# A change to a kernel

A Trainium2 kernel in raw Bass. Each change is traced through the code before it is run; then its result is given, and at the end why.

## The kernel

This version passes the check below. Parts that the changes do not touch are left out, as marked.

~~~python
from contextlib import ExitStack
import numpy as np
import concourse.bass as bass
from concourse import mybir
F32 = mybir.dt.float32
F32R = mybir.dt.float32r
BF16 = mybir.dt.bfloat16
U32 = mybir.dt.uint32
ALU = mybir.AluOpType
ACT = mybir.ActivationFunctionType
AX = mybir.AxisListType
P = 128
# ... lines 13 to 16 left out
E, HID = 8, 256
# ... lines 18 to 51 left out
def attention(nc, a, x2_dram):
    ctx = ExitStack()
    with ctx:
# ... lines 55 to 351 left out
        def _(act):
            act.sem_inc(exp_done.sem, 2)
            act.sem_inc(outs_read.sem, 2)
            def hi_part(sec, n, dst, src, scale=1.0, bias=None):
                act.wait_ge(work_ready.sem, sec(work_ready, n + 1))
                if bias is not None:
                    ins = act.activation(dst, src, ACT.Identity, bias=bias, scale=1.0)
                elif scale != 1.0:
                    ins = act.mul(dst, src, scale)
# ... lines 361 to 386 left out
            def batch(i, last):
# ... lines 388 to 390 left out
                hi_part(attend, 0, max_hi[:], work_bank(attend, 0)[0:HC, :], scale=-1.0)
# ... lines 392 to 394 left out
                for h in range(H):
                    if h == M1_STEP:
                        hi_part(attend, 4, max_hi[:], work_bank(attend, 4)[0:HC, :], scale=-1.0)
# ... lines 398 to 412 left out
                hi_part(cross, 4, xmax[0:H, :], work_bank(cross, 4)[0:H, :], scale=-1.0)
# ... lines 414 to 425 left out
        def _(dve):
# ... lines 427 to 446 left out
            def lo_part(sec, k, dst, src, hi, scale=1.0, bias=None):
# ... lines 448 to 451 left out
                elif scale != 1.0:
                    ins = dve.scalar_tensor_tensor(out=dst, in0=src, scalar=scale, in1=hi.bitcast(F32),
# ... lines 454 to 473 left out
            def maxima(sec, h):
                for t in range(NQ):
# ... lines 476 to 479 left out
                    dve.tensor_tensor_reduce(out=scratch[:, n % 2, 0:w], in0=scores[n % 2][:, 0:w],
                                             in1=row_mask[:, T - w:T], scale=1.0, scalar=LOWEST,
                                             op0=ALU.add, op1=ALU.max,
                                             accum_out=row_max[:, t, h:h + 1]).then_inc(scores_read.sem, 1)
            def normalise(sec, g):
# ... lines 485 to 495 left out
            def batch(i, last):
# ... lines 497 to 512 left out
                lo_part(attend, 0, max_lo[:], work_bank(attend, 0)[0:HC, :], max_hi[:], scale=-1.0)
# ... lines 514 to 522 left out
                for step in range(H + 2):
                    for h in PASS1_AT.get(step, ()):
                        maxima(attend, h)
                    if step == M1_STEP:
                        lo_part(attend, 3, max_lo[:], work_bank(attend, 4)[0:HC, :], max_hi[:], scale=-1.0)
                    if step % GH == 1 and step > 1:
                        normalise(attend, step // GH - 1)
# ... lines 530 to 548 left out
                lo_part(cross, 4, xmax[32:32 + H, :], work_bank(cross, 4)[0:H, :], xmax[0:H, :], scale=-1.0)
                for g in range(NG):
                    normalise(cross, g)
# ... lines 552 to 568 left out
        def _(pe):
# ... lines 570 to 583 left out
            def feat(c, s=slice(None)):
                return feat_hi[:, c, s], feat_lo[:, c, s]
            def weight(n, c, s=slice(None)):
                return w_hi[n][:, c, s], w_lo[n][:, c, s]
            def by_features(sec, n, w, m):
                out = fill(sec, n)
                passes(out[:], [(weight(w, c, slice(m * P, (m + 1) * P)), feat(c)) for c in range(NC)])\
                    .then_inc(work_ready.sem, 1)
            def by_tokens(sec, n, w, u):
                out = fill(sec, n)
                for t in (2 * u, 2 * u + 1):
                    ins = passes(out[:, D * (t % 2):D * (t % 2 + 1)],
                                 [(feat(c, slice(t * P, (t + 1) * P)), weight(w, c)) for c in range(NC)])
# ... lines 597 to 645 left out
                for c in range(NC):
                    turn(sec, 9 + c, P, lambda t: o_tok[:, t, c * P:(c + 1) * P])
                pe.wait_ge(work_free.sem, sec(work_free, 11))
                for u in range(2):
                    by_tokens(sec, 11 + u, w, u)
            def batch(i, last):
                project, attend, cross = (Section(s, i, last) for s in ("project", "attend", "cross"))
                start = Section("start", i)
                side = [] if last else project_steps(project)
                pe.wait_ge(stack_loaded[0].sem, start(stack_loaded[0], 0))
                for h in range(HC):
                    rows(attend, h)
                    if h and side:
                        side.pop(0)()
                for step in side:
                    step()
                turn_maxima(attend, 0, NQ * HC, 0, HC)
                pe.wait_ge(ctx_split.sem, attend(ctx_split, 1))
                for m in range(NC):
                    out = fill(attend, 1 + m)
                    passes(out[:, 0:M], [(weight("xk", c, slice(m * P, (m + 1) * P)),
                                          (ctx_hi[:, c, 0:M], ctx_lo[:, c, 0:M])) for c in range(2)])\
                        .then_inc(work_ready.sem, 1)
                out = fill(attend, 3)
                passes(out[:, 0:D], [((ctx_hi[:, c, :], ctx_lo[:, c, :]), weight("xv", c))
                                     for c in range(2)]).then_inc(work_ready.sem, 1)
                pe.wait_ge(stack_loaded[1].sem, start(stack_loaded[1], 0))
                for step in range(H + 2):
                    for h in PASS1_AT.get(step, ()):
                        rows(attend, h)
                    if step == M1_STEP:
                        turn_maxima(attend, 4, NQ * H, HC, H)
                    if step % HC == 0 and step < H:
                        pe.wait_ge(max_loaded[step // HC].sem, attend(max_loaded[step // HC], 32))
                    if step == 1:
                        pe.wait_ge(v_ready.sem, start(v_ready, 0))
                    for k in range(3):
                        if step < H:
                            columns(attend, step, k)
                        if 1 <= step <= H:
                            weigh(attend, step - 1, k)
                    if step % GH == 1 and step > 1:
                        turn_outs(attend, step // GH - 1)
                finish(attend, "p")
                norm_turn(cross)
                pe.wait_ge(work_free.sem, cross(work_free, 2))
                for m in range(NC):
                    by_features(cross, 2 + m, "xq", m)
                pe.wait_ge(work_free.sem, cross(work_free, 4))
                pe.wait_ge(heads_ready.sem, attend(heads_ready, 1))
                for n in range(2 * NQ):
                    t, c = n // 2, n % 2
                    pe.wait_ge(scores_read.sem, cross(scores_read, n - 1))
                    pe.matmul(scores[n % 2][:], qk[0][:, c, t * P:(t + 1) * P], xk_hi_heads[:, c, :],
                              start=True, stop=True).then_inc(scores_ready.sem, 1)
                turn_maxima(cross, 4, 2 * NQ, 0, H)
                pe.wait_ge(work_free.sem, cross(work_free, 5))
                for p in range(H // 2 + 1):
                    if p < H // 2:
                        pe.wait_ge(exp_done.sem, cross(exp_done, p - 1))
                        c, s = p // GH, slice((p % GH) * P, (p % GH + 1) * P)
                        passes(scores_t[p % 2][:], [((xk_hi_heads[:, c, s], xk_lo_heads[:, c, s]),
                                                     (qk[0][:, c, :], qk[1][:, c, :]))], stop=False)
                        pe.matmul(scores_t[p % 2][:], pick_max[:, p, :], xmax[:], start=False, stop=True)\
                          .then_inc(scores_t_ready.sem, 1)
                    if p:
                        n, g = p - 1, (p - 1) // 2
                        pe.wait_ge(exp_done.sem, cross(exp_done, n + 1))
                        if n % 2 == 0:
                            pe.wait_ge(outs_read.sem, cross(outs_read, g - 1))
                        base = 2 * VW * (n % 2)
                        pe.matmul(outs[g % 2][base:base + 2 * VW, :], xv_ones[:, n, :],
                                  probs[(3 * H + n) % NP_TILES][:], start=True, stop=True,
                                  tile_position=(0, base)).then_inc(probs_used.sem, 1)
                    if p >= 4 and p % 2 == 0:
                        turn_outs(cross, p // 2 - 2)
                turn_outs(cross, NG - 1)
                finish(cross, "xo")
            for step in project_steps(Section("project")):
                step()
# ... lines 726 to 732 stand in the diff
REGION = TOKENS + P
SLOT_TILES = -(-(PAIRS // P + E - 1) // UNROLL) * UNROLL
PAD_TILES = SLOT_TILES - PAIRS // P
RQ = 8
assert PAD_TILES == E == RQ
RG = TOKENS // (RQ * P)
class Flow:
    def __init__(self, sem, first=0, per=1):
        self.sem, self.first, self.per = sem, first, per
    def at(self, u, n):
        return self.per * u + (self.first + self.per * n)
def run_pipeline(engine, units, stages):
    for s in range(2 * UNROLL):
        for lag, stage in stages:
            if s >= lag:
                stage(s - lag, (s - lag) % UNROLL)
    with engine.Fori(2, units // UNROLL) as i:
        for s in range(UNROLL):
            for lag, stage in stages:
                stage(UNROLL * i + (s - lag), (s - lag) % UNROLL)
    for s in range(max(lag for lag, _ in stages)):
        for lag, stage in stages:
            if s < lag:
                stage(units + s - lag, (s - lag) % UNROLL)
def mixture(nc, a, x2_dram, out):
    ctx = ExitStack()
    with ctx:
        def sb(name, shape, dt=F32, into=ctx):
            return into.enter_context(nc.sbuf_tensor(name, shape, dt))
        up_hi = sb("up_hi", [P, NE, NC, 2 * HID], F32R)
        up_lo = sb("up_lo", [P, NE, NC, 2 * HID], F32R)
        down_hi = sb("down_hi", [P, NE, HID // P, D], F32R)
        down_lo = sb("down_lo", [P, NE, HID // P, D], F32R)
        eye = sb("f_eye", [P, P])
        where = sb("where", [P, 2, SLOT_TILES], U32)
        regions = nc.dram_tensor("regions", (E * REGION + PAD_TILES * P, ROW), F32, kind="Internal").ap()
        shares = nc.dram_tensor("shares", (PAIRS + 2 * PAD_TILES * P, D), F32, kind="Internal").ap()
        weights = (up_hi, up_lo, down_hi, down_lo)
        route(nc, a, x2_dram, weights, eye, where, regions)
        swiglu(nc, weights, eye, where=where, regions=regions, shares=shares)
        swiglu(nc, weights, eye, x2_dram=x2_dram, shares=shares, out=out)
def route(nc, a, x2_dram, weights, eye, where, regions):
    up_hi, up_lo, down_hi, down_lo = weights
    ctx = ExitStack()
    with ctx:
        def sb(name, shape, dt=F32):
            return ctx.enter_context(nc.sbuf_tensor(name, shape, dt))
        def bank(name):
            return ctx.enter_context(nc.psum_tensor(name, [P, 512], F32))
        def sem(name):
            return ctx.enter_context(nc.semaphore(name))
        router = sb("router", [P, NC, E])
        expert_bias = sb("expert_bias", [P, E])
        expert_no = sb("expert_no", [P, E])
        region_start = sb("region_start", [P, E + 1])
        before = sb("before", [P, P])
        before_bf = sb("before_bf", [P, P], BF16)
        ones_bf = sb("ones_bf", [P, P], BF16)
        up_to = sb("up_to", [P, E, E])
        tile_no = sb("tile_no", [P, SLOT_TILES])
        tile_start = sb("tile_start", [P, TOKENS // P])
        pad_dest = sb("pad_dest", [P, 2, RQ])
        part_no = sb("part_no", [P, 1])
        power = sb("f_power", [P, RQ])
        raw_up = sb("raw_up", [P, NC, 2 * HID])
        raw_down = sb("raw_down", [P, HID // P, D])
        x_in = sb("f_x_in", [P, RQ, D])
        stats = sb("f_stats", [P, RQ, 6])
        mean_var = sb("f_mean_var", [P, RQ, 2])
        rstd = sb("f_rstd", [P, RQ])
        rows = [sb(f"rows{n}", [P, 2, RQ, ROW]) for n in range(2)]
        dest = [sb(f"dest{n}", [P, 2, RQ]) for n in range(2)]
        feat = sb("f_feat", [P, NC, RQ * P])
        logits = sb("logits", [P, RQ, E])
        top_logit = sb("top_logit", [P, RQ])
        weight_sum = sb("weight_sum", [P, RQ])
        weight = sb("weight", [P, RQ, E])
        biased = sb("biased", [P, RQ, E])
        top = sb("top", [P, RQ, 8])
        top_at = sb("top_at", [P, RQ, 8], U32)
# ... lines 813 to 865 left out
        def _(sp):
# ... lines 867 to 872 left out
            assert len(consts) == 12
# ... lines 874 to 893 left out
        def _(pool):
# ... lines 895 to 902 left out
            for g in range(RG):
# ... lines 904 to 911 left out
                for j in range(2 * RQ):
                    pool.indirect_dma_start(
                        regions, bass.IndirectOffsetOnAxis(slot_no[g % 2][:, j:j + 1], 0),
                        rows[g % 2][:, j // RQ, j % RQ, :], None).then_inc(scattered[g % 2].sem, 16)
            pool.wait_ge(pads_ready, 1)
            for e in range(E):
                pool.indirect_dma_start(regions, bass.IndirectOffsetOnAxis(pad_no[:, e:e + 1], 0),
# ... lines 919 to 940 left out
        def _(dve):
# ... lines 942 to 944 left out
            for g in range(RG):
# ... lines 946 to 1012 left out
                assert steps[0] == dve_step.per, steps
# ... lines 1014 to 1049 left out
            dve.tensor_copy(where[:, 0, :], tile_row[:])
            step(dve.tensor_copy(where[:, 1, :], tile_expert[:]))
# ... lines 1052 to 1060 left out
                    for u in range(2):
                        for t in range(4):
                            ins = pe.transpose(turned[2 * c + u][:, t * P:(t + 1) * P],
                                               rows[g % 2][:, 0, 4 * u + t, c * P:(c + 1) * P], eye[:])
                        ins.then_inc(turned_ready.sem, 1)
                pe.wait_ge(feat_ready.sem, 4 * (g + 1))
                for q in range(RQ):
                    for c in range(NC):
                        ins = pe.matmul(logit_bank[:, E * q:E * (q + 1)], feat[:, c, q * P:(q + 1) * P],
                                        router[:, c, :], start=c == 0, stop=c == NC - 1)
                ins.then_inc(logits_ready.sem, 1)
                pe.wait_ge(chosen_ready.sem, chosen_ready.at(g, 1))
                flat = chosen_bf[:].rearrange("p q e -> p (q e)")
                pe.matmul(rank_bank[:, 0:RQ * E], before_bf[:], flat, start=True, stop=False)
                for d in range(1, RQ):
                    pe.matmul(rank_bank[:, E * d:E * RQ], ones_bf[:], flat[:, 0:E * (RQ - d)],
                              start=False, stop=d == RQ - 1)
                for q in range(RQ):
                    ins = pe.matmul(rank_bank[:, RQ * E:(RQ + 1) * E], ones_bf[:], flat[:, E * q:E * (q + 1)],
                                    start=q == 0, stop=q == RQ - 1)
                ins.then_inc(ranks_ready.sem, 1)
def swiglu(nc, weights, eye, where=None, regions=None, shares=None, x2_dram=None, out=None):
    shared = x2_dram is not None
    name = "s_" if shared else "e_"
    up_hi, up_lo, down_hi, down_lo = weights
    units = TOKENS // P if shared else SLOT_TILES
    ctx = ExitStack()
    with ctx:
        def sb(n, shape, dt=F32):
            return ctx.enter_context(nc.sbuf_tensor(name + n, shape, dt))
        def bank(n):
            return ctx.enter_context(nc.psum_tensor(name + n, [P, 512], F32))
        def sem(n):
            return ctx.enter_context(nc.semaphore(name + n))
        rows = [sb(f"rows{n}", [P, ROW]) for n in range(UNROLL)]
        x_hi = [sb(f"x_hi{n}", [P, D], F32R) for n in range(2)]
        x_lo = [sb(f"x_lo{n}", [P, D], F32R) for n in range(2)]
        tanh = [sb(f"tanh{n}", [P, HID]) for n in range(2)]
        gated = [sb(f"gated{n}", [P, HID]) for n in range(2)]
        hidden = [sb(f"hidden{n}", [P, HID]) for n in range(2)]
        hid_hi = [sb(f"hid_hi{n}", [P, HID], F32R) for n in range(2)]
        hid_lo = [sb(f"hid_lo{n}", [P, HID], F32R) for n in range(2)]
        y = [sb(f"y{n}", [P, D]) for n in range(UNROLL)]
        turned_x = [bank(f"turned_x{n}") for n in range(2)]
        ups = [bank(f"ups{n}") for n in range(2)]
        turned = [bank(f"turned{n}") for n in range(2)]
        downs = [bank(f"downs{n}") for n in range(2)]
        loaded = [sem(f"loaded{n}") for n in range(UNROLL)]
        stored = [sem(f"stored{n}") for n in range(UNROLL)]
        turned_x_ready = Flow(sem("turned_x_ready"))
        x_hi_done = Flow(sem("x_hi_done"))
        x_ready = Flow(sem("x_ready"), 2)
        ups_ready = Flow(sem("ups_ready"), 2)
        tanh_done = Flow(sem("tanh_done"))
        gated_ready = Flow(sem("gated_ready"))
        ups_free = Flow(sem("ups_free"), UNROLL)
        turned_ready = Flow(sem("turned_ready"))
        hid_hi_done = Flow(sem("hid_hi_done"))
        hid_ready = Flow(sem("hid_ready"), 2)
        downs_ready = Flow(sem("downs_ready"), 2)
        y_ready = Flow(sem("y_ready"), UNROLL)
        pool_pause, pause = sem("pool_pause"), sem("pause")
        if shared:
            x_norm = [sb(f"x_norm{n}", [P, D]) for n in range(2)]
            share = [[sb(f"share{k}{n}", [P, D]) for n in range(UNROLL)] for k in range(2)]
            total = [sb(f"total{n}", [P, D]) for n in range(UNROLL)]
            stats = [sb(f"stats{n}", [P, 6]) for n in range(2)]
            mean_var = [sb(f"mean_var{n}", [P, 2]) for n in range(2)]
            rstd = [sb(f"rstd{n}", [P, 1]) for n in range(2)]
            power = sb("power", [P, 1])
            share_loaded = [[sem(f"share{k}_loaded{n}") for n in range(UNROLL)] for k in range(2)]
            stats_ready = Flow(sem("stats_ready"))
            var_ready = Flow(sem("var_ready"))
            eps_added = Flow(sem("eps_added"))
            rstd_ready = Flow(sem("rstd_ready"))
            norm_ready = Flow(sem("norm_ready"))
            share_step = Flow(sem("share_step"))
            shares_added = Flow(sem("shares_added"))
        else:
            place = [sb(f"place{n}", [P, 1], U32) for n in range(UNROLL)]
# ... lines 1141 to 1148 stand in the diff
        block = ctx.enter_context(nc.Block())
        @block.sync
        def _(sp):
            if shared:
                x2t = x2_dram.rearrange("b t d -> (b t) d")
                outt = out.rearrange("b t d -> (b t) d")
                def load(u, r):
                    if not isinstance(u, int) or u >= UNROLL:
                        sp.wait_ge(norm_ready.sem, norm_ready.at(u, 1 - UNROLL))
                        sp.wait_ge(shares_added.sem, shares_added.at(u, 1 - UNROLL))
                    sp.dma_start(rows[r][:, 0:D], x2t[bass.ds(P * u, P), :]).then_inc(loaded[r], 16)
                    for k in range(2):
                        sp.dma_start(share[k][r][:], shares[bass.ds(P * u + k * TOKENS, P), :])\
                          .then_inc(share_loaded[k][r], 16)
# ... lines 1163 to 1169 stand in the diff
                with sp.Fori(0, units // UNROLL) as i:
                    for r in range(UNROLL):
                        u = UNROLL * i + r
                        sp.wait_ge(ups_free.sem, ups_free.at(u, 1 - UNROLL))
                        sp.wait_ge(place_ready.sem, place_ready.at(u, 1 - UNROLL))
                        row = sp.value_load(where[0:1, 0, bass.ds(u, 1)], min_val=0,
                                            max_val=E * REGION + (PAD_TILES - 1) * P)
                        sp.dma_start(rows[r][:], regions[bass.ds(row, P), :]).then_inc(loaded[r], 16)
        @block.gpsimd
        def _(pool):
            if shared:
                pool.memset(power[:], -0.5)
                def rstd_of(u, r):
                    s = r % 2
                    pool.wait_ge(var_ready.sem, var_ready.at(u, 1))
                    pool.sem_inc(pool_pause, 1)
                    pool.tensor_scalar(rstd[s][:], mean_var[s][:, 1:2], EPS, None, ALU.add)\
                        .then_inc(eps_added.sem, 1)
                    pool.wait_ge(eps_added.sem, eps_added.at(u, 1))
                    pool.tensor_tensor(rstd[s][:], rstd[s][:], power[:], ALU.pow).then_inc(rstd_ready.sem, 1)
                def add_shares(u, r):
                    for k in range(2):
                        pool.wait_ge(share_loaded[k][r], times(u, r))
                    if not isinstance(u, int) or u >= UNROLL:
                        pool.wait_ge(y_ready.sem, y_ready.at(u, 1 - UNROLL))
                    pool.tensor_tensor(total[r][:], share[0][r][:], share[1][r][:], ALU.add)\
                        .then_inc(share_step.sem, 1)
                    pool.wait_ge(share_step.sem, share_step.at(u, 1))
                    pool.tensor_tensor(total[r][:], total[r][:], rows[r][:, 0:D], ALU.add)\
                        .then_inc(shares_added.sem, 1)
                run_pipeline(pool, units, ((0, rstd_of), (1, add_shares)))
            else:
                pool.sem_inc(place_ready.sem, UNROLL)
                def read_place(u, r):
                    pool.wait_ge(loaded[r], times(u, r))
                    wait_stored(pool, u, r)
                    pool.sem_inc(pool_pause, 1)
                    pool.tensor_copy(place[r][:], rows[r][:, D + 1:D + 2]).then_inc(place_ready.sem, 1)
                def scatter(u, r):
                    pool.wait_ge(place_ready.sem, place_ready.at(u, 1))
                    pool.wait_ge(y_ready.sem, y_ready.at(u, 1))
# ... lines 1211 to 1217 stand in the diff
        @block.scalar
        def _(act):
            def x_part(u, r):
                s = r % 2
                act.wait_ge(turned_x_ready.sem, turned_x_ready.at(u, 1))
                act.wait_ge(ups_ready.sem, ups_ready.at(u, -1))
                act.copy(x_hi[s][:], turned_x[s][:, 0:D]).then_inc(x_hi_done.sem, 1)
            def tanh_part(u, r):
                s = r % 2
                act.wait_ge(ups_ready.sem, ups_ready.at(u, 1))
                act.activation(tanh[s][:], ups[s][:, 0:HID], ACT.Tanh, scale=0.5).then_inc(tanh_done.sem, 1)
            def hidden_part(u, r):
                s = r % 2
                act.wait_ge(turned_ready.sem, turned_ready.at(u, 1))
                act.wait_ge(downs_ready.sem, downs_ready.at(u, -1))
                act.copy(hid_hi[s][:], turned[s][:, 0:HID]).then_inc(hid_hi_done.sem, 1)
            def output(u, r):
# ... lines 1235 to 1242 stand in the diff
            dve.sem_inc(ups_free.sem, UNROLL)
            dve.sem_inc(hid_ready.sem, 2)
            dve.sem_inc(y_ready.sem, UNROLL)
            def normalise(u, r):
                s = r % 2
                dve.wait_ge(loaded[r], times(u, r))
                dve.bn_stats(stats[s][:], rows[r][:, 0:D]).then_inc(stats_ready.sem, 1)
                dve.wait_ge(stats_ready.sem, stats_ready.at(u, 1))
                dve.sem_inc(pause, 1)
                dve.bn_aggr(mean_var[s][:], stats[s][:]).then_inc(var_ready.sem, 1)
            def scale(u, r):
                s = r % 2
                dve.wait_ge(rstd_ready.sem, rstd_ready.at(u, 1))
                dve.tensor_scalar(x_norm[s][:], rows[r][:, 0:D], mean_var[s][:, 0:1], rstd[s][:, 0:1],
                                  ALU.subtract, ALU.mult).then_inc(norm_ready.sem, 1)
            def x_part(u, r):
                s = r % 2
                dve.wait_ge(x_hi_done.sem, x_hi_done.at(u, 1))
                dve.tensor_tensor(x_lo[s][:], turned_x[s][:, 0:D], x_hi[s][:].bitcast(F32),
                                  ALU.subtract).then_inc(x_ready.sem, 1)
            def gate(u, r):
                s = r % 2
                dve.wait_ge(tanh_done.sem, tanh_done.at(u, 1))
                dve.scalar_tensor_tensor(out=gated[s][:], in0=tanh[s][:], scalar=1.0, in1=ups[s][:, 0:HID],
                                         op0=ALU.add, op1=ALU.mult).then_inc(gated_ready.sem, 1)
                dve.wait_ge(gated_ready.sem, gated_ready.at(u, 1))
                dve.scalar_tensor_tensor(out=hidden[s][:], in0=gated[s][:],
                                         scalar=0.5 if shared else rows[r][:, D:D + 1],
                                         in1=ups[s][:, HID:2 * HID], op0=ALU.mult, op1=ALU.mult)\
                    .then_inc(ups_free.sem, 1)
            def hidden_part(u, r):
                s = r % 2
                dve.wait_ge(hid_hi_done.sem, hid_hi_done.at(u, 1))
                dve.tensor_tensor(hid_lo[s][:], turned[s][:, 0:HID], hid_hi[s][:].bitcast(F32),
                                  ALU.subtract).then_inc(hid_ready.sem, 1)
            def output(u, r):
                dve.wait_ge(downs_ready.sem, downs_ready.at(u, 1))
                dve.wait_ge(shares_added.sem, shares_added.at(u, 1))
# ... lines 1281 to 1290 stand in the diff
            pe.sem_inc(downs_ready.sem, 2)
            def passes(bank_part, pairs):
                todo = [(w, x) for (wh, wl), (xh, xl) in pairs for w, x in ((wh, xh), (wl, xh), (wh, xl))]
# ... lines 1294 to 1303 stand in the diff
                s = r % 2
                if shared:
                    pe.wait_ge(norm_ready.sem, norm_ready.at(u, 1))
                else:
                    pe.wait_ge(loaded[r], times(u, r))
                pe.wait_ge(x_ready.sem, x_ready.at(u, -1))
                src = x_norm[s] if shared else rows[r]
                for c in range(NC):
# ... lines 1312 to 1319 stand in the diff
                                    (of(up_hi, e, c), of(up_lo, e, c))) for c in range(NC)])\
                    .then_inc(ups_ready.sem, 1)
            def turn_hidden(u, r):
                s = r % 2
                pe.wait_ge(ups_free.sem, ups_free.at(u, 1))
                pe.wait_ge(hid_ready.sem, hid_ready.at(u, -1))
                for c in range(HID // P):
# ... lines 1327 to 1340 stand in the diff
    bias = -(slopes[:, None] * np.arange(T, dtype=np.float32)[None, :]).astype(np.float32)
    hi = (bias.view(np.uint32) & np.uint32(0xFFFFF000)).view(np.float32)
    alibi = np.stack([hi, bias - hi]).reshape(2, H // 2, NQ, D)
    k = np.arange(P)
    tri = np.where(k[:, None] > k[None, :], MASKED, 0.0).astype(np.float32)
    row_mask = np.zeros((P, T), np.float32)
    row_mask[:, T - P:] = tri.T
    head_mask = np.repeat((k[:, None] // DH == np.arange(HC)[None, :])[:, :, None], M, 2)
    pick = np.zeros((2 * 32, H // 2, P), np.float32)
    for h in range(H):
        for r in (h, 32 + h):
            pick[r, h // 2, M * (h % 2):M * (h % 2 + 1)] = 1.0
    return {"eye": np.eye(P, dtype=np.float32), "tri": tri, "row_mask": row_mask,
            "head_mask": head_mask.astype(np.float32), "pick_max": pick.reshape(2 * 32, NQ, D),
            "alibi": alibi, **routing_tables()}
def routing_tables():
    p = np.arange(P)
    rows = {"expert_no": np.arange(E), "region_start": np.arange(E + 1) * REGION,
            "up_to": (np.arange(E)[None, :] <= np.arange(E)[:, None]).astype(int),
            "tile_no": np.arange(SLOT_TILES), "tile_start": np.arange(TOKENS // P) * P}
    tables = {n: np.broadcast_to(v, (P,) + v.shape) for n, v in rows.items()}
    k, q = np.arange(2)[None, :, None], np.arange(RQ)[None, None, :]
    tables["dest"] = k * TOKENS + q * P + p[:, None, None]
    tables["pad_dest"] = PAIRS + (k * RQ + q) * P + p[:, None, None]
    tables["part_no"] = p[:, None]
    tables["before"] = p[:, None] < p[None, :]
    return {n: v.astype(np.float32) for n, v in tables.items()}
def layouts(v):
    kv = v["L0_xattn_Wkv"].reshape(H, 2, DH, DC)
    bkv = v["L0_xattn_bkv"].reshape(H, 2, DH)
    ups = [np.concatenate([w1, w3], -1) for w1, w3 in zip(v["L0_ffn_w1"], v["L0_ffn_w3"])]
    ups.append(np.concatenate([v["L0_ffn_sw1"], v["L0_ffn_sw3"]], -1))
    d = {"x": v["x"], "ctx": v["ctx_768"].transpose(0, 2, 1),
         "w_xk": kv[:, 0].reshape(D, DC).T, "w_xv": kv[:, 1].reshape(D, DC).T,
         "w_xq": v["L0_xattn_Wq"].T, "w_xo": v["L0_xattn_Wo"].T, "w_p": v["L0_attn_Wp"].T,
         "xq_bias": v["L0_xattn_bq"].reshape(NC, P).T, "xk_bias": bkv[:, 0].reshape(NC, P).T,
         "xv_bias": np.broadcast_to(bkv[:, 1].reshape(1, D), (P, D)),
         "xo_bias": np.broadcast_to(v["L0_xattn_bo"], (P, D)),
         "w_up": np.stack(ups),
         "w_down": np.concatenate([v["L0_ffn_w2"], v["L0_ffn_sw2"][None]], 0),
         "router_w": v["L0_ffn_router_w"],
         "expert_bias": np.broadcast_to(v["L0_ffn_expert_bias"], (P, E))}
    for n in "qkv":
        d["w_" + n] = v["L0_attn_W" + n].T
        d["a_" + n] = v["L0_attn_A" + n].T
        d["b_" + n] = v["L0_attn_B" + n]
    return d
def kernel(**inputs):
    import concourse.bacc as bacc
    from concourse.bass_utils import run_bass_kernel_spmd
    nc = bacc.Bacc("TRN2", target_bir_lowering=False, num_devices=1)
    arrays, aps = {}, {}
    host = {**layouts({k: np.asarray(v) for k, v in inputs.items()}), **constants()}
    for name, value in host.items():
        arrays["in_" + name] = np.ascontiguousarray(value)
        aps[name] = nc.dram_tensor("in_" + name, value.shape, F32, kind="ExternalInput").ap()
    out = nc.dram_tensor("out", (B, T, D), F32, kind="ExternalOutput").ap()
    x2 = nc.dram_tensor("x2", (B, T, D), F32, kind="Internal").ap()
    attention(nc, aps, x2)
    mixture(nc, aps, x2, out)
    r = run_bass_kernel_spmd(nc, [arrays], core_ids=[0])
    return r.results[0]["out"]
~~~

## The check

Each version is built for the chip and then run in the instruction-level simulator with its race detector on. The run must end, and the outputs must be finite and agree with the reference within bounds. A version can fail by a data race, a semaphore race, a deadlock, NaN or inf, wrong values, a read of memory that it has not written, or a refusal by the build. The simulator fills memory that was never written with NaN and refuses most reads of bytes that still belong to an earlier tile. The race detector takes semaphore waits and drains, with what follows from them, as order. Queue order serves between TensorE's matmuls and transposes, except in the row-tile case below; on another engine it does not order a compute instruction's write after an earlier compute instruction's read, whatever the distance. It also counts as data races, when nothing orders them, two engines on one PSUM bank and 32-partition quadrant, reads included; two matmuls from different row tiles of one tiling mode into one bank and quadrant; and two Pool instructions in which different Q7 cores both read or both write the same 16 partitions, the cores being counted from each operand's start partition. A wait on an engine's compute instruction covers its earlier compute instructions. Most reads of SBUF or PSUM bytes last written under another tensor's name are refused, padding included.

## Change 1, to the kernel above

~~~diff
--- before.py
+++ after.py
@@ -726,7 +726,7 @@
             with pe.Fori(0, B - 1) as i:
                 batch(i, False)
             batch(B - 1, True)
-UNROLL = 4
+UNROLL = 8
 ROW = D + 2
 TOKENS = B * T
 PAIRS = 2 * TOKENS
@@ -1141,8 +1141,8 @@
             place_ready = Flow(sem("place_ready"), UNROLL)
             share_step = place_ready
         def times(u, r):
-            return 4 * u + (16 - 4 * r)
-        assert 16 == 4 * UNROLL
+            return 16 // UNROLL * u + (16 - 16 // UNROLL * r)
+        assert 16 % UNROLL == 0
         def wait_stored(engine, u, r):
             if not isinstance(u, int) or u >= UNROLL:
                 engine.wait_ge(stored[r], times(u, r) - 16)
@@ -1163,7 +1163,7 @@
                 def store(u, r):
                     sp.wait_ge(y_ready.sem, y_ready.at(u, 1))
                     sp.dma_start(outt[bass.ds(P * u, P), :], y[r][:]).then_inc(stored[r], 16)
-                run_pipeline(sp, units, ((0, load), (6, store)))
+                run_pipeline(sp, units, ((0, load), (7, store)))
                 for r in range(UNROLL):
                     sp.wait_ge(stored[r], 16 * (units // UNROLL))
             else:
@@ -1211,7 +1211,7 @@
                     pool.sem_inc(pool_pause, 1)
                     pool.indirect_dma_start(shares, bass.IndirectOffsetOnAxis(place[r][:, 0:1], 0),
                                             y[r][:], None).then_inc(stored[r], 16)
-                run_pipeline(pool, units, ((0, read_place), (3, scatter)))
+                run_pipeline(pool, units, ((4, scatter), (0, read_place)))
                 for n in range(UNROLL):
                     pool.wait_ge(stored[n], 16 * (units // UNROLL))
         lag = 1 if shared else 0
@@ -1235,8 +1235,10 @@
                 act.wait_ge(downs_ready.sem, downs_ready.at(u, 1))
                 wait_stored(act, u, r)
                 act.copy(y[r][:], downs[r % 2][:, 0:D]).then_inc(y_ready.sem, 1)
-            stages = ((lag, x_part), (lag + 1, tanh_part), (lag + 2, hidden_part))
-            run_pipeline(act, units, stages if shared else stages + ((lag + 3, output),))
+            if shared:
+                run_pipeline(act, units, ((4, hidden_part), (1, x_part), (2, tanh_part)))
+            else:
+                run_pipeline(act, units, ((3, hidden_part), (0, x_part), (4, output), (1, tanh_part)))
         @block.vector
         def _(dve):
             dve.sem_inc(x_ready.sem, 2)
@@ -1281,10 +1283,11 @@
                 wait_stored(dve, u, r)
                 dve.tensor_tensor(y[r][:], downs[r % 2][:, 0:D], total[r][:], ALU.add)\
                     .then_inc(y_ready.sem, 1)
-            stages = ((lag, x_part), (lag + 1, gate), (lag + 2, hidden_part))
             if shared:
-                stages = ((1, scale), (0, normalise)) + stages + ((lag + 3, output),)
-            run_pipeline(dve, units, stages)
+                run_pipeline(dve, units, ((1, scale), (4, hidden_part), (1, x_part), (5, output),
+                                          (0, normalise), (2, gate)))
+            else:
+                run_pipeline(dve, units, ((3, hidden_part), (0, x_part), (1, gate)))
         @block.tensor
         def _(pe):
             pe.sem_inc(ups_ready.sem, 2)
@@ -1294,10 +1297,12 @@
                 for j, (w, x) in enumerate(todo):
                     ins = pe.matmul(bank_part, w, x, start=j == 0, stop=j == len(todo) - 1)
                 return ins
-            def expert(u):
-                if shared:
-                    return slice(E, E + 1)
-                return bass.ds(pe.value_load(where[0:1, 1, bass.ds(u, 1)], min_val=0, max_val=E - 1), 1)
+            expert = {"up": slice(E, E + 1), "down": slice(E, E + 1)}
+            def load_expert(use):
+                def stage(u, r):
+                    expert[use] = bass.ds(pe.value_load(where[0:1, 1, bass.ds(u, 1)],
+                                                        min_val=0, max_val=E - 1), 1)
+                return stage
             def of(w, e, c):
                 return w[:, e, c, :].rearrange("p o n -> p (o n)")
             def turn_x(u, r):
@@ -1312,8 +1317,7 @@
                     ins = pe.transpose(turned_x[s][:, c * P:(c + 1) * P], src[:, c * P:(c + 1) * P], eye[:])
                 ins.then_inc(turned_x_ready.sem, 1)
             def up(u, r):
-                s = r % 2
-                e = expert(u)
+                s, e = r % 2, expert["up"]
                 pe.wait_ge(x_ready.sem, x_ready.at(u, 1))
                 pe.wait_ge(ups_free.sem, ups_free.at(u, -1))
                 passes(ups[s][:], [((x_hi[s][:, c * P:(c + 1) * P], x_lo[s][:, c * P:(c + 1) * P]),
@@ -1327,14 +1331,16 @@
                     ins = pe.transpose(turned[s][:, c * P:(c + 1) * P], hidden[s][:, c * P:(c + 1) * P], eye[:])
                 ins.then_inc(turned_ready.sem, 1)
             def down(u, r):
-                s = r % 2
-                e = expert(u)
+                s, e = r % 2, expert["down"]
                 pe.wait_ge(hid_ready.sem, hid_ready.at(u, 1))
                 pe.wait_ge(y_ready.sem, y_ready.at(u, -1))
                 passes(downs[s][:, 0:D], [((hid_hi[s][:, c * P:(c + 1) * P], hid_lo[s][:, c * P:(c + 1) * P]),
                                            (of(down_hi, e, c), of(down_lo, e, c))) for c in range(HID // P)])\
                     .then_inc(downs_ready.sem, 1)
-            run_pipeline(pe, units, ((lag, turn_x), (lag + 1, up), (lag + 2, turn_hidden), (lag + 3, down)))
+            stages = ((lag + 3, turn_hidden), (lag, turn_x), (lag + 4, down), (lag + 1, up))
+            if not shared:
+                stages = ((1, load_expert("up")), (4, load_expert("down"))) + stages
+            run_pipeline(pe, units, stages)
 def constants():
     start = 2.0 ** (-2.0 ** (-(np.log2(H) - 3)))
     slopes = np.array([start * start ** i for i in range(H)], np.float32)
~~~

### Trace

1. Hunks, in order.
 - `UNROLL = 8`: sizes `rows`, `y`, `share`, `total`, `place`, the semaphores `loaded`, `stored`, `share_loaded`, the `first` of `ups_free`, `y_ready`, `place_ready`, `SLOT_TILES`, and the `run_pipeline` trips.
 - `times`: threshold formula for `loaded`, `stored`, `share_loaded`.
 - SP `store` lag 6 to 7.
 - Pool: `scatter` lag 4, placed before `read_place`.
 - Scalar: new order, `hidden_part` one step later (shared 4, expert 3), expert `output` 4.
 - Vector: same delay; shared `output` lag 5; new order.
 - Tensor: `expert` becomes a dict filled by `load_expert` stages; `turn_hidden` lag+3, `down` lag+4, new order.

2. Sizes. `by_features` fills a 512-column bank over all tokens, so T=512 and NQ=4; NC=2, D=256. `RG = TOKENS // (RQ * P)` suggests TOKENS/P is a multiple of 8, so PAIRS/P is a multiple of 16. SLOT_TILES = ceil((n+7)/8)*8 = n+8, so `assert PAD_TILES == E == RQ` holds. The prologue covers 16 units and the loop starts at group 2; shared units = 4B, so for the loop to have a trip B must be at least 6. The line giving B is left out.

3. Space. Weights: 2*36864 + 2*18432 = 110592 bytes. Shared pass: rows 8256, x_hi/x_lo 4096, tanh/gated/hidden 6144, hid 4096, y 8192, x_norm 2048, share 16384, total 8192, about 57.4 KB. The sum is near 169 KB against about 208 KiB. PSUM keeps eight banks. Semaphores in the pass are roughly 50. Nothing is over a limit.

4. Thresholds. u=3, r=3: 6+16-6 = 16. u=11, r=3: 22+10 = 32. In the loop with s<lag, s-lag = r-8, so 2(8i+r-8)+16-2r = 16i, the count for group i-1. `wait_stored` asks 16 less, the previous store of that slot. The final `16 * (units // UNROLL)` matches one store per group. The counts agree.

5. `run_pipeline`: prologue s=0..15, loop i from 2 with u=16+s-lag, epilogue units+s-lag. With lag 7, store gets 0..8, then 9 onward, then units-7..units-1. No unit is skipped.

6. Shared deadlock question. At step t, PE runs turn_hidden(t-4), turn_x(t-1), down(t-5), up(t-2). Vector runs scale(t-1), hidden(t-4), x(t-1), output(t-5), normalise(t), gate(t-2). Scalar runs hidden(t-4), x(t-1), tanh(t-2).
 turn_hidden(t-4) needs gate(t-4), Vector step t-2, and hidden(t-6), step t-2. turn_x needs scale(t-1), first in Vector's step. down needs hidden(t-5), step t-1, and output(t-7), step t-2. up needs x(t-2), step t-1, and gate(t-4). Vector's output(t-5) needs down(t-5), which waits on nothing later in Vector's order. gate(t-2) needs tanh, after up(t-2), whose needs are met.
 SP's load(t) follows store(t-8), needing output(t-8) at Vector step t-3. No cycle appears; step 0 and the epilogue use the same order with stages missing.

7. Expert deadlock question. PE: loads, turn_hidden(t-3), turn_x(t), down(t-4), up(t-1). Scalar: hidden(t-3), x(t), output(t-4), tanh(t-1). Vector: hidden(t-3), x(t), gate(t-1). Pool: scatter(t-4) then read_place(t).
 scatter(t-4) blocks read_place(t). Who needs place(t)? SP load(t+8), through `place_ready.at(u, 1 - UNROLL)`, and scatter(t) four steps later. y(t-4) needs only down(t-4) and stored(t-12), from Pool step t-8. SP's load(t) needs gate(t-8) and place(t-8). All earlier, so it proceeds.

8. `hidden[s]`: gate(u) overwrites what PE's turn_hidden(u-2) reads, and gate itself waits only `tanh_done` and `gated_ready`. Does delaying `hidden_part` open a race? Shared: hidden_part(u-2) runs at step u+2, as does gate(u), and is listed second against last. Expert: both at step u+1, hidden_part first. Its `hid_hi_done` wait follows Scalar's `turned_ready` wait, so the transpose is complete. The new order is exactly what keeps this closed.

9. Other two-slot buffers.
 - `gated`, `tanh`: tanh(u) follows `ups_ready`(u), and up(u) waited `ups_free.at(u, -1)`, value u+7 with 8 initial, so gate(u-2) is complete.
 - `x_hi`: Scalar waits `ups_ready.at(u, -1)`, up(u-2). `x_lo` follows through `x_hi_done`.
 - `turned_x`: `x_ready.at(u, -1)`. `turned`: `hid_ready.at(u, -1)`. `hid_hi`/`hid_lo`: `downs_ready.at(u, -1)`.
 - `downs`: `y_ready.at(u, -1)`, value u+7, output(u-2).
 Each PSUM bank has a single role, so readers and writers meet only through these waits.

10. `x_norm[s]`: scale(u) runs at step u+1; x_part(u-2) ran at step u-1 and waited `x_hi_done`, hence PE's read. `stats`: scale(u-2), at step u-1, waited `rstd_ready`, which follows bn_aggr(u-2). `mean_var`: the wait on bn_stats(u) covers scale(u-2) ahead of it. `rstd`: Pool waits `var_ready`(u), after scale(u-2). These hold.

11. Eight-slot buffers. Shared `rows`/`share`: load waits norm and shares_added of u-8. `total`: `y_ready.at(u, 1 - UNROLL)`, output(u-8). Pool reads `rows` in add_shares(t-1) after waiting var_ready(t), whose chain includes `loaded` for t-1. Expert `rows`: gate(u-8) done implies PE's and Vector's reads; place_ready covers Pool. `place` and `y`: `wait_stored` for u-8.

12. `load_expert`: lags 1 and 4 equal those of `up` and `down` in the expert pass (lag=0), and come first in each step, so each register value is made and used in the same step, epilogue included. `where` was written in the previous section. In the shared pass the dict keeps `slice(E, E + 1)`. No stale value.

13. Register pressure: the loop bodies double, with eight `value_load`s on SP and sixteen on PE. Values live only a step; the Trainium skill does not say a limit, and no printed line refuses it.

14. Weighing: no fault was found. The riskiest access is gate's write to `hidden[s]`, closed by `hidden_part` standing earlier in the step with `dve.wait_ge(hid_hi_done.sem, hid_hi_done.at(u, 1))`. The residue is the unseen B and register allocation. The forecast is a pass.

Verdict before the run: it passes the check (chance of passing: 83 in 100).

### Result

The version passed the check.

## Why change 1 passed

A near version deadlocked:

~~~text
DeadlockException: Deadlock detected!
simulate(): machine quiescent with 8 timeline(s) still parked — deadlock:
  Core 0: PL waits for an instruction of its own.
  The program has branches, so an instruction said to be still to come may never run.
  Core 0: PL is stuck at I-5876 (EventSemaphore, just before kernel.py:1207): e_stored0 (Sem171) is 0 and must be >= 16. PL I-5883 (DMACopy, kernel.py:1212) would add 16, but comes 4 instructions after this wait, on the same engine; 2 more instructions would add to it.
[cut]
~~~

From that version to this one:

~~~diff
--- before.py
+++ after.py
@@ -727,5 +727,5 @@
                 batch(i, False)
             batch(B - 1, True)
-UNROLL = 4
+UNROLL = 8
 ROW = D + 2
 TOKENS = B * T
@@ -1142,6 +1142,6 @@
             share_step = place_ready
         def times(u, r):
-            return 4 * u + (16 - 4 * r)
-        assert 16 == 4 * UNROLL
+            return 16 // UNROLL * u + (16 - 16 // UNROLL * r)
+        assert 16 % UNROLL == 0
         def wait_stored(engine, u, r):
             if not isinstance(u, int) or u >= UNROLL:
@@ -1212,5 +1212,5 @@
                     pool.indirect_dma_start(shares, bass.IndirectOffsetOnAxis(place[r][:, 0:1], 0),
                                             y[r][:], None).then_inc(stored[r], 16)
-                run_pipeline(pool, units, ((0, read_place), (4, scatter)))
+                run_pipeline(pool, units, ((4, scatter), (0, read_place)))
                 for n in range(UNROLL):
                     pool.wait_ge(stored[n], 16 * (units // UNROLL))
~~~

The closest risk is Pool waiting for its own later work. In the expert pass `read_place(u)` calls `wait_stored`, which needs the previous scatter from the same slot. Only `scatter` raises `stored[r]`, on the same in-order Pool stream.

Here the previous user is u-8, and `((4, scatter), (0, read_place))` issues scatter(u-8) at step u-4. At u=8, r=0 the threshold is 2*8+16-16 = 16, and scatter(0) was issued at step 4. Even at equal distance, scatter would come first in the step.

The near version had `UNROLL = 4` with `((0, read_place), (4, scatter))`. At step 4, read_place(4) waits for 4*4+16-16 = 16 on `stored[0]`, but scatter(0) follows it in that same step. The message shows this: I-5876 needs `e_stored0` at 16, and I-5883, which would add 16, comes later on the same engine. The rule comes from the code and the message.

By the printed lines, eight slots or the reversed order would each let this wait be met; no run of either alone is shown. The original four-slot kernel was protected by `(3, scatter)`, which issued scatter(u-4) at step u-1. `times` keeps each group worth 16 with eight slots.

On a chip. No chip run of this version is shown, and a pass in the simulator leaves that open.

The trace in hindsight. The pass was foreseen, with a gap. Step 7 came nearest: it placed scatter(t-12) at Pool step t-8 for `output`, but did not test `read_place`'s own wait on scatter(t-8), issued at step t-4. Step 11 listed `wait_stored` only as protection against overwriting.

Step 8 is false in "The new order is exactly what keeps this closed", said of Vector's stage order. PE's order closes it too: turn_hidden(u-2) is listed before up(u) in the same step, and gate(u) follows up(u) through `ups_ready` and `tanh_done`.

Step 2 rested on an unseen B and an assumed bank width, and step 13 on unseen register limits; the pass settles that the build accepts them and the run ends.

To carry over. When a pipeline's lag or slot count changes, check each engine that waits for the release of a slot it releases itself: the releasing stage must be issued before that wait, so compare lag with slot count and, when they are equal, the stage order.
